# A change to a kernel

A Trainium2 kernel in raw Bass. Each change is traced through the code before it is run; then its result is given, and at the end why.

## The inputs

From the reference program:

~~~python
kernel_name = 'mk_seq_postln_d1_jaxref_r8_e00cc0'
~~~

The reference program's inputs, by name, type and shape:

~~~text
L0_attn_hidden_states: float32 [16, 256, 128]
L0_attn_in_w_cls: float32 [384, 128]
L0_attn_in_b_cls: float32 [384]
L0_attn_out_w_cls: float32 [128, 128]
L0_attn_out_b_cls: float32 [128]
L0_attn_in_w_loc: float32 [384, 128]
L0_attn_in_b_loc: float32 [384]
L0_attn_out_w_loc: float32 [128, 128]
L0_attn_out_b_loc: float32 [128]
L0_ffn_gate_w: float32 [64, 128]
L0_ffn_gate_bias: float32 [64]
L0_ffn_We_gate: float32 [64, 128, 64]
L0_ffn_We_up: float32 [64, 128, 64]
L0_ffn_We_down: float32 [64, 64, 128]
L0_ffn_Ws_gate: float32 [128, 64]
L0_ffn_Ws_up: float32 [128, 64]
L0_ffn_Ws_down: float32 [64, 128]
~~~

## The kernel

This version passes the check below. Parts that the changes do not touch are left out, as marked.

~~~python
import numpy as np
import concourse.bass as bass
from concourse import mybir
from contextlib import ExitStack
P = 128
BATCH, SEQ, E = 16, 256, 128
HEADS, DH, WIN = 16, 8, 16
NG, GH = 4, 4
TOK = BATCH * SEQ
NT = SEQ // P
QT = P - 2 * WIN
QN = [QT, QT, SEQ - 2 * QT]
NW = len(QN)
XW = QT * (NW - 1) + P
EXP, F, TOPK, NGRP, TOPG = 64, 64, 8, 8, 4
GS = EXP // NGRP
NPAIR = EXP // 2 + 1
QUARTERS = 4
QTOK = TOK // QUARTERS
SUB = 512
NSUB = QTOK // SUB
NEG = -1e30
EPS = 1e-5
ROUTE_SCALE = 2.5
SM_SCALE = 1.0 / float(np.sqrt(DH))
C_ID = 0
C_MQ = C_ID + P
C_MT = C_MQ + NW * P
C_SELM = C_MT + NW * QT
C_HEAD = C_SELM + NG * P
C_J = C_HEAD + HEADS
C_TOK = C_J + EXP + 2
C_C = C_TOK + NT * P
C_N = C_C + 3
B_QK, B_V, B_O, B_N = 0, 8 * P, 9 * P, 10 * P
W_QK = 0
W_V = W_QK + 8 * P
W_O, W_OC, W_QC, W_KC, W_VC = (W_V + P * n for n in range(1, 6))
W_G = W_VC + P
W_BQC, W_BKC, W_BVC = W_G + EXP, W_G + EXP + 1, W_G + EXP + 2
W_N = W_BVC + 1
def build(nc, x, wsmall, brows, gbias, wexp, consts, out):
    f32, f32r, bf16 = mybir.dt.float32, mybir.dt.float32r, mybir.dt.bfloat16
    ALU, ACT, AX = mybir.AluOpType, mybir.ActivationFunctionType, mybir.AxisListType
    ctx = ExitStack()
    with ctx:
        def sb(name, shape, dt=f32):
            return ctx.enter_context(nc.sbuf_tensor(name, shape, dt))
        def sem(name):
            return ctx.enter_context(nc.semaphore(name))
        def hold(eng):
            eng.sem_inc(holds, 1)
        cst = sb("cst", [P, C_N])
        wts = sb("wts", [P, W_N])
        x1_all = sb("x1_all", [P, TOK // P, E])
        x1Th = sb("x1Th", [P, TOK], f32r)
# ... lines 57 to 65 left out
        brow_r = sb("brow_r", [4, B_N], f32r)
        ones_r = sb("ones_r", [2, SEQ], f32r)
        gb = sb("gb", [P, EXP])
        neg_half = sb("neg_half", [P, 4])
        ident = cst[:, C_ID:C_ID + P]
        head_mask = cst[:, C_HEAD:C_HEAD + HEADS]
        jsel = cst[:, C_J:C_J + EXP + 2]
        c_q, c_k, c_b = (cst[:, C_C + n:C_C + n + 1] for n in range(3))
        xin = sb("xin", [P, 2, NT, E])
        xres = sb("xres", [P, NT, E])
        xT = sb("xT", [P, 2, XW])
        hi4 = sb("hi4", [P, 2 * SEQ], f32r)
        QB = sb("QB", [P, 2, NG, SEQ], f32r)
        KP = sb("KP", [P, 2, NG, XW], f32r)
        V = sb("V", [P, 2, NW, HEADS, 32])
# ... lines 81 to 86 left out
        ctxn = sb("ctxn", [P, NG, GH, DH])
        ctxT = sb("ctxT", [P, SEQ])
        cq = sb("cq", [P, 1])
        qblk = sb("qblk", [P, HEADS])
        cqt = sb("cqt", [P, HEADS])
        cmax = sb("cmax", [HEADS, 2])
        ca = sb("ca", [HEADS, SEQ])
        csum = sb("csum", [HEADS, 2])
        cat = sb("cat", [P, NT, HEADS])
# ... lines 96 to 104 left out
        x1t = sb("x1t", [P, NT, E])
        x1Tf = sb("x1Tf", [P, SEQ])
        th = sb("th", [P, NT, EXP])
        sg = sb("sg", [P, NT, EXP])
# ... lines 109 to 115 left out
        msk = sb("msk", [P, NT, EXP])
        top = sb("top", [P, NT, 8])
        rep = sb("rep", [P, NT, EXP])
        sel = sb("sel", [P, NT, EXP])
        wun = sb("wun", [P, NT, EXP])
        wsum = sb("wsum", [P, NT])
        wrec = sb("wrec", [P, NT])
        wn = sb("wn", [P, NT, EXP])
        wcat = sb("wcat", [P, NT, 2, EXP], f32r)
        wraw = sb("wraw", [P, 3, 3, P])
        wh = sb("wh", [P, 3, 3, P], f32r)
        wl = sb("wl", [P, 3, 3, P], f32r)
        wsel = sb("wsel", [P, 3, 2, F], f32r)
        SG, SU, H = (V[:].rearrange("p i w h c -> p (i w h c)")[:, NSUB * SUB * n:NSUB * SUB * (n + 1)]
                     .rearrange("p (s n) -> p s n", s=NSUB) for n in range(3))
        hh = sb("hh", [P, 3, NSUB, SUB], f32r)
        hl = sb("hl", [P, 3, NSUB, SUB], f32r)
        YT = sb("YT", [P, NSUB, SUB])
        ybuf = Pe[:].rearrange("p r g q -> p (r g q)")[:, 0:NSUB * SUB]
        yr = ybuf.rearrange("p (s t e) -> p s t e", s=NSUB, e=E)
        yst = sb("yst", [P, 4, 6])
        ymv = sb("ymv", [P, 4, 2])
        yve = sb("yve", [P, 4])
        yrs = sb("yrs", [P, 4])
        yo = sb("yo", [P, NSUB, 4, E])
        bank = [ctx.enter_context(nc.psum_tensor(f"bank{n}", [P, 512], f32)) for n in range(8)]
        bkF, bkB = bank[0], bank[1]
        S_bk, ST_bk = bank[2:4], bank[4:6]
        bkT, bkC = bank[6], bank[7]
        bkTb = bkT[:].bitcast(bf16)
        G_bk, U_bk, W_bk, Y_bk = (bank[0], bank[2]), (bank[3], bank[4]), (bank[5], bkB), bank[6:8]
        ld_c, ld_x, ld_r, cst_ok, pool_c = sem("ld_c"), sem("ld_x"), sem("ld_r"), sem("cst_ok"), sem("pool_c")
        xfree = sem("xfree")
        xT_ps, xT_sb = sem("xT_ps"), sem("xT_sb")
        qk_ps, qk_hi, qk_sb = sem("qk_ps"), sem("qk_hi"), sem("qk_sb")
        v_ps, v_sb = sem("v_ps"), sem("v_sb")
        cu_s, cr_s = sem("cu_s"), sem("cr_s")
        s_ps, smax, m_ps, m_sb = sem("s_ps"), sem("smax"), sem("m_ps"), sem("m_sb")
        st_ps, expd, pv_ps, cn, cT_ps = sem("st_ps"), sem("expd"), sem("pv_ps"), sem("cn"), sem("cT_ps")
        b_ps = sem("b_ps")
        wr_s, poolq = sem("wr_s"), sem("poolq")
        clsP, clsA, clsV = sem("clsP"), sem("clsA"), sem("clsV")
        mb_s, backq = sem("mb_s"), sem("backq")
        o_ps, dveq, var_s, pw_s, x1_s = sem("o_ps"), sem("dveq"), sem("var_s"), sem("pw_s"), sem("x1_s")
        x1T_ps, x1T_sb, g_ps, th_s, wc_s, w_ps, wT_s = (sem(n) for n in (
            "x1T_ps", "x1T_sb", "g_ps", "th_s", "wc_s", "w_ps", "wT_s"))
        x1c_s, x1l_s = sem("x1c_s"), sem("x1l_s")
        holds = sem("holds")
        yq = sem("yq")
        ld_w, wh_s, wl_s, wsel_s = sem("ld_w"), sem("wh_s"), sem("wl_s"), sem("wsel_s")
        g_ps2, u_ps, w_b, sg_s, su_s, h_s, hh_s, hl_s, y_ps = (sem(n) for n in (
            "g_ps2", "u_ps", "w_b", "sg_s", "su_s", "h_s", "hh_s", "hl_s", "y_ps"))
        yT_s, yt_ps, yrr, yvar, ypw, yo_s, st_o = (sem(n) for n in (
            "yT_s", "yt_ps", "yrr", "yvar", "ypw", "yo_s", "st_o"))
        block = ctx.enter_context(nc.Block())
        NQ = 4
        NS = NW * GH
        TRIOS = NPAIR // 3
        ATQ, BKQ = 10, 17
        @block.sync
        def _(sp):
            sp.dma_start(cst[:], consts).then_inc(ld_c, 16)
            sp.dma_start(wts[:], wsmall).then_inc(ld_c, 16)
            sp.dma_start(brow[:], brows).then_inc(ld_c, 16)
            sp.dma_start(gb[:], gbias.partition_broadcast(P)).then_inc(ld_c, 16)
            xv = x.rearrange("(b t p) e -> b p t e", t=NT, p=P)
            def load_x(b, u):
                sp.dma_start(xin[:, u], xv[b]).then_inc(ld_x, 16)
            def load_residual(b):
                sp.wait_ge(xfree, b + 1)
                hold(sp)
                sp.dma_start(xres[:], xv[b]).then_inc(ld_r, 16)
            load_x(0, 0)
            sp.wait_ge(ld_x, 16)
            load_x(1, 1)
            sp.dma_start(wraw[:, 0], wexp[0]).then_inc(ld_w, 16)
            load_residual(0)
            with sp.Fori(0, BATCH // 2 - 1) as i:
                for u in range(2):
                    sp.wait_ge(clsV, 14 * i + 7 * u + 6)
                    hold(sp)
                    load_x(2 * i + 2 + u, u)
                    load_residual(2 * i + 1 + u)
            load_residual(BATCH - 1)
            def load(j, n, pair):
                sp.wait_ge(wl_s, n)
                hold(sp)
                sp.wait_ge(ld_w, 16 * n)
                hold(sp)
                sp.dma_start(wraw[:, (j + 1) % 3], wexp[pair]).then_inc(ld_w, 16)
            ov = out.rearrange("(q t p) e -> q p t e", t=SUB // P, p=P)
            def store(q, s):
                i = NSUB * q + s - NSUB
                sp.wait_ge(yo_s, i + 1)
                hold(sp)
                sp.wait_ge(st_o, 16 * i + 32)
                hold(sp)
                sp.dma_start(ov[i], yo[:, s]).then_inc(st_o, 16)
            def load_trio(q, k, stores):
                for j in range(3):
                    load(j, q * NPAIR + 3 * k + j + 1, 3 * k + j + 1)
                    if stores and j < NSUB:
                        store(q, j)
            with sp.Fori(0, TRIOS) as k:
                load_trio(0, k, False)
            with sp.Fori(1, QUARTERS) as q:
                load_trio(q, 0, False)
                load_trio(q, 1, True)
                with sp.Fori(2, TRIOS) as k:
                    load_trio(q, k, False)
            for s in range(NSUB):
                store(QUARTERS, s)
            sp.wait_ge(st_o, 16 * QUARTERS * NSUB + 32)
        @block.gpsimd
        def _(pool):
            pool.memset(ones_r[:].bitcast(f32), 1.0).then_inc(pool_c, 1)
            pool.memset(xT[:], 0.0).then_inc(pool_c, 1)
            pool.memset(KP[:].bitcast(f32), 0.0).then_inc(pool_c, 1)
            pool.memset(V[:], 0.0).then_inc(pool_c, 1)
            pool.memset(negmb[:], 0.0).then_inc(pool_c, 1)
            pool.memset(gtop[:], 3e38).then_inc(pool_c, 1)
            pool.memset(ctxT[:], 0.0).then_inc(pool_c, 1)
            pool.memset(cpad[:], 0.0).then_inc(pool_c, 1)
            pool.memset(neg_half[:], -0.5).then_inc(pool_c, 1)
            pool.sem_inc(x1c_s, 1)
            pool.wait_ge(pool_c, 9)
            pool.memset(V[:, :, :, :, DH:DH + 1], 1.0).then_inc(pool_c, 1)
            pool.wait_ge(pool_c, 10)
            def layernorm1(b):
                pool.wait_ge(var_s, b + 1)
                pool.tensor_tensor(rstd[:], veps[:], neg_half[:, 0:NT], ALU.pow).then_inc(pw_s, 1)
                pool.wait_ge(x1_s, b + 1)
                pool.tensor_copy(x1_all[:, bass.ds(NT * b, NT), :], x1t[:]).then_inc(x1c_s, 1)
            def low_x1(b):
                pool.wait_ge(x1T_sb, 2 * b + 2)
                pool.tensor_tensor(x1Tl[:, bass.ds(SEQ * b, SEQ)], x1Tf[:],
                                   x1Th[:, bass.ds(SEQ * b, SEQ)].bitcast(f32),
                                   ALU.subtract).then_inc(x1l_s, 1)
            def expert_shares(b):
                pool.wait_ge(wr_s, b + 1)
                pool.tensor_tensor(wn[:], wun[:], wrec[:].unsqueeze(2).broadcast_to((P, NT, EXP)),
                                   ALU.mult).then_inc(poolq, 1)
                pool.wait_ge(poolq, 3 * b + 1)
                hold(pool)
                pool.tensor_scalar(wn[:], wn[:], ROUTE_SCALE, None, ALU.mult).then_inc(poolq, 1)
                pool.wait_ge(poolq, 3 * b + 2)
                hold(pool)
                pool.tensor_copy(wcat[:, :, 0], wn[:]).then_inc(poolq, 1)
                pool.wait_ge(poolq, 3 * b + 3)
                pool.tensor_tensor(wcat[:, :, 1], wn[:], wcat[:, :, 0].bitcast(f32), ALU.subtract).then_inc(wc_s, 1)
            def low_part(j, n):
                pool.wait_ge(wh_s, n + 1)
                pool.tensor_tensor(wl[:, j], wraw[:, j], wh[:, j].bitcast(f32), ALU.subtract).then_inc(wl_s, 1)
            def low_hidden(j, s, n):
                pool.wait_ge(hh_s, NSUB * n + s + 1)
                pool.tensor_tensor(hl[:, j, s], H[:, s], hh[:, j, s].bitcast(f32),
                                   ALU.subtract).then_inc(hl_s, 1)
# ... lines 273 to 278 left out
            low_part(0, 0)
            layernorm1(BATCH - 1)
            def trio(q, k, tail, start=False, divide=False):
                for j in range(3):
                    n = q * NPAIR + 3 * k + j
                    if not (start and j == 0):
                        low_hidden((j + 2) % 3, 1, n - 1)
                    low_part((j + 1) % 3, n + 1)
                    low_hidden(j, 0, n)
                    if start and j == 0:
                        low_x1(BATCH - 1)
                    if divide and j == 0:
                        expert_shares(BATCH - 1)
                    if tail and j > 0:
                        inverse_out(q, j - 1)
            def inverse_out(q, s):
                pool.wait_ge(yvar, NSUB * q + s - NSUB + 1)
                pool.tensor_tensor(yrs[:], yve[:], neg_half[:], ALU.pow).then_inc(ypw, 1)
            trio(0, 0, False, start=True)
            trio(0, 1, False, divide=True)
            with pool.Fori(2, TRIOS) as k:
                trio(0, k, False)
            with pool.Fori(1, QUARTERS) as q:
                trio(q, 0, True)
                with pool.Fori(1, TRIOS) as k:
                    trio(q, k, False)
            low_hidden(2, 1, QUARTERS * NPAIR - 1)
            for s in range(NSUB):
                inverse_out(QUARTERS, s)
        @block.scalar
        def _(act):
            act.wait_ge(ld_c, 64)
            act.activation(ident_b[:], ident, ACT.Copy).then_inc(cst_ok, 1)
            act.activation(maskq_b[:].rearrange("p w k -> p (w k)"), cst[:, C_MQ:C_MQ + NW * P], ACT.Copy).then_inc(cst_ok, 1)
            act.activation(maskt_b[:].rearrange("p w k -> p (w k)"), cst[:, C_MT:C_MT + NW * QT], ACT.Copy).then_inc(cst_ok, 1)
            act.activation(selm_b[:].rearrange("p w k -> p (w k)"), cst[:, C_SELM:C_SELM + NG * P], ACT.Copy).then_inc(cst_ok, 1)
            act.activation(tok_r[:].rearrange("p w k -> p (w k)"), cst[0:4, C_TOK:C_TOK + NT * P], ACT.Copy).then_inc(cst_ok, 1)
            act.activation(brow_h[:], brow[:], ACT.Copy).then_inc(cst_ok, 1)
            act.preload_act_table(ACT.Exp)
            act.sem_inc(expd, 2)
            act.sem_inc(cu_s, 1)
            act.sem_inc(cr_s, 1)
            act.sem_inc(th_s, 1)
            act.sem_inc(wT_s, 1)
            act.sem_inc(v_sb, 1)
            def x_rows(b, u):
                act.wait_ge(xT_ps, b + 1)
                act.activation(xT[:, u, WIN:WIN + SEQ], bkF[:, 0:SEQ], ACT.Copy).then_inc(xT_sb, 1)
            def high(b, k):
                act.wait_ge(qk_ps, NQ * b + k + 1)
                act.activation(hi4[:], bkF[:], ACT.Copy).then_inc(qk_hi, 1)
            def values(b, u):
                act.wait_ge(v_ps, b + 1)
                act.activation(V[:, u, :, :, 0:DH],
                               bkF[:, 0:NW * P].rearrange("p (w h d) -> p w h d", w=NW, h=HEADS),
                               ACT.Copy).then_inc(v_sb, 1)
            def max_row(b, t):
                act.wait_ge(m_ps, NW * b + t + 1)
                act.activation(negmT[:, 0:QN[t]], bkTb[:, 0:QN[t]], ACT.Copy).then_inc(m_sb, 1)
            def exps(b, t, groups=range(GH)):
                for r in groups:
                    act.wait_ge(st_ps, NS * b + GH * t + r + 1)
                    act.activation(Pe[:, r, :, 0:QN[t]],
                                   ST_bk[r % 2][:, 0:NG * QN[t]].rearrange("p (g q) -> p g q", g=NG),
                                   ACT.Exp, scale=SM_SCALE).then_inc(expd, 1)
            def context(b, t):
                act.wait_ge(pv_ps, NW * b + t + 1)
                act.activation(cu[:, 0:NG * QN[t]], bkC[:, 0:NG * QN[t]], ACT.Copy).then_inc(cu_s, 1)
            def ctx_rows(b, t):
                act.wait_ge(cT_ps, NW * b + t + 1)
                lo = 1 if t == 0 else 0
                act.activation(ctxT[:, QT * t + lo:QT * t + QN[t]], bkT[:, lo:QN[t]],
                               ACT.Copy).then_inc(cr_s, 1)
            def x1_rows(b):
                act.wait_ge(x1T_ps, b + 1)
                act.activation(x1Tf[:], bkB[:, 0:SEQ], ACT.Copy).then_inc(x1T_sb, 1)
                act.activation(x1Th[:, bass.ds(SEQ * b, SEQ)], bkB[:, 0:SEQ], ACT.Copy).then_inc(x1T_sb, 1)
            def gate_tanh(b):
                act.wait_ge(g_ps, b + 1)
                act.activation(th[:].rearrange("p j e -> p (j e)"), bkB[:, 0:NT * EXP], ACT.Tanh,
                               scale=0.5).then_inc(th_s, 1)
            def route_rows(b):
                act.wait_ge(w_ps, b + 1)
                act.activation(wT_all[:, bass.ds(SEQ * b, SEQ)], bkB[:, 0:SEQ], ACT.Copy).then_inc(wT_s, 1)
            def batch(b, u, back, front):
                max_row(b, 0)
                if front:
                    x_rows(b + 1, 1 - u)
                exps(b, 0, range(0, 2))
                if front:
                    high(b + 1, 0)
                exps(b, 0, range(2, GH))
                max_row(b, 1)
                if back:
                    x1_rows(b - 1)
                    gate_tanh(b - 1)
                act.wait_ge(clsP, 6 * b + 1)
                act.activation(cq[:], bkB[:, 0:1], ACT.Identity, bias=wts[:, W_BQC:W_BQC + 1]).then_inc(clsA, 1)
                context(b, 0)
                exps(b, 1)
                act.wait_ge(clsV, 7 * b + 3)
                act.activation(ca[:], bkB[0:HEADS, 0:SEQ], ACT.Exp, bias=cmax[:, 1:2], scale=SM_SCALE,
                               accum_out=csum[:, 0:1]).then_inc(clsA, 1)
                if front:
                    high(b + 1, 1)
                context(b, 1)
                ctx_rows(b, 0)
                max_row(b, 2)
                if front:
                    high(b + 1, 2)
                exps(b, 2, range(0, 2))
                if front:
                    high(b + 1, 3)
                exps(b, 2, range(2, GH))
                ctx_rows(b, 1)
                if front:
                    values(b + 1, 1 - u)
                context(b, 2)
                ctx_rows(b, 2)
                if back:
                    route_rows(b - 1)
            x_rows(0, 0)
            for k in range(NQ):
                high(0, k)
            values(0, 0)
            batch(0, 0, False, True)
            with act.Fori(0, BATCH // 2 - 1) as i:
                batch(2 * i + 1, 1, True, True)
                batch(2 * i + 2, 0, True, True)
            def high_part(j, n):
                act.wait_ge(ld_w, 16 * n + 16)
                act.wait_ge(y_ps, NSUB * n + 1)
                act.activation(wh[:, j], wraw[:, j], ACT.Copy).then_inc(wh_s, 1)
            high_part(0, 0)
            batch(BATCH - 1, 1, True, False)
            act.preload_act_table(ACT.Silu)
            act.sem_inc(sg_s, 2)
            act.sem_inc(yT_s, 2)
            def hidden(s, n):
                act.wait_ge(g_ps2, NSUB * n + s + 1)
                act.wait_ge(su_s, NSUB * n + s + 1)
                act.activation(SG[:, s], G_bk[s][:], ACT.Silu).then_inc(sg_s, 1)
            def high_hidden(j, s, n):
                act.wait_ge(h_s, NSUB * n + s + 3)
                act.activation(hh[:, j, s], H[:, s], ACT.Copy).then_inc(hh_s, 1)
            def out_rows(q, s):
                act.wait_ge(y_ps, NSUB * q * NPAIR + s + 4)
                act.activation(YT[:, s], Y_bk[s][:], ACT.Copy).then_inc(yT_s, 1)
            def trio(q, k, tail, start=False, route=False):
                for j in range(3):
                    n = q * NPAIR + 3 * k + j
                    hidden(0, n)
                    if tail and j == 0:
                        out_rows(q, 0)
                    if not (start and j == 0):
                        high_hidden((j + 2) % 3, 1, n - 1)
                    high_part((j + 1) % 3, n + 1)
                    hidden(1, n)
                    if start and j < 2:
                        (x1_rows, gate_tanh)[j](BATCH - 1)
                    if tail and j == 0:
                        out_rows(q, 1)
                    high_hidden(j, 0, n)
                    if route and j == 1:
                        route_rows(BATCH - 1)
            trio(0, 0, False, start=True)
            trio(0, 1, False, route=True)
            with act.Fori(2, TRIOS) as k:
                trio(0, k, False)
            with act.Fori(1, QUARTERS) as q:
                trio(q, 0, True)
                with act.Fori(1, TRIOS) as k:
                    trio(q, k, False)
            high_hidden(2, 1, QUARTERS * NPAIR - 1)
            for s in range(NSUB):
                out_rows(QUARTERS, s)
        @block.vector
        def _(dve):
            links = {}
            def link(ins, base, chain):
                links[chain] += 1
                ins.then_inc(chain, 1)
                dve.wait_ge(chain, base + links[chain])
            dve.wait_ge(cst_ok, 6)
            dve.scalar_tensor_tensor(brow_r[:], brow_h[:].bitcast(f32), c_b[0:4], brow[:],
                                     ALU.mult, ALU.add).then_inc(cst_ok, 1)
            dve.wait_ge(pool_c, 10)
            dve.sem_inc(smax, 2)
            dve.sem_inc(cn, 1)
            dve.sem_inc(xfree, 1)
            def rows_of(b, k, u):
                dve.wait_ge(qk_hi, NQ * b + k + 1)
                g = 2 * (k % 2)
                dst, c = (QB[:, u, g:g + 2, :], c_q) if k < 2 else (KP[:, u, g:g + 2, WIN:WIN + SEQ], c_k)
                dve.scalar_tensor_tensor(dst, hi4[:].bitcast(f32).rearrange("p (a s) -> p a s", a=2), c,
                                         bkF[:].rearrange("p (a s) -> p a s", a=2),
                                         ALU.mult, ALU.add).then_inc(qk_sb, 1)
            def maxima(b, t, groups=range(GH)):
                n = QN[t]
                for r in groups:
                    dve.wait_ge(s_ps, NS * b + GH * t + r + 1)
                    dve.tensor_reduce(negm[0:n, t % 2, r], S_bk[r % 2][0:n, :].rearrange("p (g k) -> p g k", g=NG),
                                      AX.X, ALU.max, negate=True).then_inc(smax, 1)
                if groups[-1] < GH - 1:
                    return
                dve.wait_ge(smax, NS * b + GH * (t + 1) + 2)
                link(dve.tensor_copy(negmb[0:n, :, 0:NG], negm[0:n, t % 2]), ATQ * b, dveq)
                dve.tensor_tensor(negmb[0:n, :, NG:2 * NG], negm[0:n, t % 2], negmb[0:n, :, 0:NG],
                                  ALU.subtract).then_inc(mb_s, 1)
            def normalise(b, t):
                n = QN[t]
                cv = bkT[0:n, :].rearrange("p (g r c) -> p g r c", g=NG, r=GH)
                dve.wait_ge(b_ps, NW * b + t + 1)
                link(dve.reciprocal(rec[0:n], cv[:, :, :, DH]), ATQ * b, dveq)
                dve.tensor_tensor(ctxn[0:n], cv[:, :, :, 0:DH],
                                  rec[0:n].unsqueeze(3).broadcast_to((n, NG, GH, DH)), ALU.mult).then_inc(cn, 1)
            def residual(b):
                base = BKQ * b
                dve.wait_ge(o_ps, b + 1)
                dve.wait_ge(ld_r, 16 * b + 16)
                dve.tensor_tensor(rr[:].rearrange("p j e -> p (j e)"), bkB[:, 0:NT * E],
                                  xres[:].rearrange("p j e -> p (j e)"), ALU.add).then_inc(xfree, 1)
                dve.wait_ge(xfree, b + 2)
                for j in range(NT):
                    last = dve.bn_stats(st6[:, j], rr[:, j])
                link(last, base, backq)
                hold(dve)
# ... lines 506 to 509 left out
            def norm1(b):
                dve.wait_ge(pw_s, b + 1)
                dve.wait_ge(x1c_s, b + 1)
                for j in range(NT):
                    last = dve.tensor_scalar(x1t[:, j], rr[:, j], mv[:, j, 0:1], rstd[:, j:j + 1],
                                             ALU.subtract, ALU.mult)
                last.then_inc(x1_s, 1)
            def group_sums(b):
                base = BKQ * b
                dve.wait_ge(th_s, b + 2)
                link(dve.tensor_scalar(sg[:], th[:], 0.5, 0.5, ALU.mult, ALU.add), base, backq)
                link(dve.tensor_tensor(sc[:], sg[:], gb[:].unsqueeze(1).broadcast_to((P, NT, EXP)), ALU.add), base, backq)
                hold(dve)
                for j in range(NT):
                    for a in range(NGRP):
                        last = dve.max(g8[:, j, a], sc[:, j, GS * a:GS * (a + 1)])
                link(last, base, backq)
                link(dve.tensor_tensor(gs[:], g8[:, :, :, 0], g8[:, :, :, 1], ALU.add), base, backq)
# ... lines 528 to 543 left out
            def top_experts(b):
                base = BKQ * b
                hold(dve)
                for j in range(NT):
                    last = dve.max(top[:, j], msk[:, j])
                link(last, base, backq)
                hold(dve)
                for j in range(NT):
                    last = dve.match_replace(rep[:, j], top[:, j], msk[:, j], -3e38)
                link(last, base, backq)
                link(dve.tensor_tensor(sel[:], rep[:], msk[:], ALU.not_equal), base, backq)
                link(dve.tensor_tensor(wun[:], sg[:], sel[:], ALU.mult), base, backq)
            def inverse_sums(b):
                base = BKQ * b
                link(dve.reduce_sum(wsum[:], wun[:], AX.X), base, backq)
                link(dve.tensor_scalar(wsum[:], wsum[:], 1e-20, None, ALU.add), base, backq)
                dve.reciprocal(wrec[:], wsum[:]).then_inc(wr_s, 1)
            def cls_max(b):
                dve.wait_ge(clsP, 6 * b + 3)
                link(dve.tensor_reduce(cmax[:, 0:1], bkB[0:HEADS, 0:SEQ], AX.X, ALU.max, negate=True), ATQ * b, dveq)
                dve.tensor_scalar(cmax[:, 1:2], cmax[:, 0:1], SM_SCALE, None, ALU.mult).then_inc(clsV, 1)
            def cls_probs(b):
                dve.wait_ge(clsA, 2 * b + 2)
                link(dve.reciprocal(csum[:, 1:2], csum[:, 0:1]), ATQ * b, dveq)
                dve.tensor_scalar(ca[:], ca[:], csum[:, 1:2], None, ALU.mult).then_inc(clsV, 1)
            def cls_ctx(b):
                dve.wait_ge(clsP, 6 * b + 6)
                link(dve.tensor_tensor(cmm[:], bkB[:, 0:HEADS], head_mask, ALU.mult), ATQ * b, dveq)
                link(dve.reduce_sum(cctx[:], cmm[:], AX.X), ATQ * b, dveq)
                dve.tensor_tensor(cpad[:, 0:1], cctx[:], wts[:, W_BVC:W_BVC + 1], ALU.add).then_inc(clsV, 1)
            def cls_copy(b, k, dst, cols):
                dve.wait_ge(clsP, 6 * b + k)
                dve.tensor_copy(dst, bkB[:, 0:cols]).then_inc(clsV, 1)
            def batch(b, u, back, front):
                links[dveq] = links[backq] = 0
                maxima(b, 0, range(2, GH))
                maxima(b, 1)
                if back:
                    residual(b - 1)
                    norm1(b - 1)
                if front:
                    rows_of(b + 1, 0, 1 - u)
                maxima(b, 2)
                dve.wait_ge(clsA, 2 * b + 1)
                dve.tensor_scalar(qblk[:], head_mask, cq[:, 0:1], None, ALU.mult).then_inc(clsV, 1)
                if back:
                    group_sums(b - 1)
                cls_copy(b, 2, cqt[:], HEADS)
                normalise(b, 0)
                cls_max(b)
                cls_probs(b)
                if front:
                    rows_of(b + 1, 1, 1 - u)
                if back:
                    keep_groups(b - 1)
                cls_copy(b, 4, cat[:].rearrange("p j h -> p (j h)"), NT * HEADS)
                if front:
                    rows_of(b + 1, 2, 1 - u)
                cls_copy(b, 5, cxb[:], HEADS)
                normalise(b, 1)
                if back:
                    top_experts(b - 1)
                if front:
                    rows_of(b + 1, 3, 1 - u)
                if back:
                    inverse_sums(b - 1)
                cls_ctx(b)
                if front:
                    maxima(b + 1, 0, range(0, 2))
                normalise(b, 2)
                assert links[dveq] == ATQ and links[backq] in (0, BKQ), links
            for k in range(NQ):
                rows_of(0, k, 0)
            maxima(0, 0, range(0, 2))
            batch(0, 0, False, True)
            with dve.Fori(0, BATCH // 2 - 1) as i:
                batch(2 * i + 1, 1, True, True)
                batch(2 * i + 2, 0, True, True)
            batch(BATCH - 1, 1, True, False)
            links[backq] = 0
            residual(BATCH - 1)
            dve.sem_inc(su_s, 2)
            dve.sem_inc(h_s, 2)
            dve.sem_inc(yrr, 2)
            dve.sem_inc(st_o, 32)
            def hidden(s, n, routed, alone=False):
                c = NSUB * n + s
                dve.wait_ge(sg_s, c + 3)
                dve.wait_ge(u_ps, c + 1)
                dve.tensor_tensor(SU[:, s], SG[:, s], U_bk[s][:], ALU.mult).then_inc(su_s, 1)
                dve.wait_ge(su_s, c + 3)
                dve.wait_ge(hl_s, c + 1)
                if routed is None:
                    dve.tensor_copy(H[:, s], SU[:, s]).then_inc(h_s, 1)
                else:
                    dve.wait_ge(w_b, routed + s + 1)
                    dve.tensor_tensor(H[:, s], SU[:, s], W_bk[0 if alone else s][:], ALU.mult).then_inc(h_s, 1)
            YL = 2
            def select(j, pair):
                dve.tensor_copy(wsel[:, (j + 1) % 3], jsel[:, bass.ds(2 * pair, 2)].unsqueeze(2)
                                .broadcast_to((P, 2, F))).then_inc(wsel_s, 1)
            def add_x1(q, s):
                i = NSUB * q + s - NSUB
                dve.wait_ge(yt_ps, i + 1)
                dve.tensor_tensor(yr[:, s], W_bk[s][:].rearrange("p (t e) -> p t e", e=E),
                                  x1_all[:, bass.ds((SUB // P) * i, SUB // P), :], ALU.add).then_inc(yrr, 1)
            def statistics(q, s):
                i = NSUB * q + s - NSUB
                links[yq] = 0
                dve.wait_ge(yrr, i + 3)
                for t in range(SUB // P):
                    last = dve.bn_stats(yst[:, t], yr[:, s, t])
                link(last, YL * i, yq)
                hold(dve)
                for t in range(SUB // P):
                    last = dve.bn_aggr(ymv[:, t], yst[:, t])
                link(last, YL * i, yq)
                dve.tensor_scalar(yve[:], ymv[:, :, 1], EPS, None, ALU.add).then_inc(yvar, 1)
            def finish(q, s):
                i = NSUB * q + s - NSUB
                dve.wait_ge(ypw, i + 1)
                dve.wait_ge(st_o, 16 * i + 16)
                for t in range(SUB // P):
                    last = dve.tensor_scalar(yo[:, s, t], yr[:, s, t], ymv[:, t, 0:1], yrs[:, t:t + 1],
                                             ALU.subtract, ALU.mult)
                last.then_inc(yo_s, 1)
                dve.wait_ge(yo_s, i + 1)
                hold(dve)
            def trio(q, k, alone):
                for j in range(3):
                    for s in range(NSUB):
                        hidden(s, q * NPAIR + 3 * k + j,
                               q * NSUB * (NPAIR - 1) + NSUB * 3 * (k - 1) + NSUB * (j + 2), alone)
                        if s == 0:
                            select(j, 3 * k + j)
                        if alone and j == 0 and s == 0:
                            inverse_sums(BATCH - 1)
            def quarter(q, tail):
                if not tail:
                    norm1(BATCH - 1)
                for s in range(NSUB):
                    hidden(s, q * NPAIR, None)
                    if s == 0:
                        select(0, 0)
                if tail:
                    for s in range(NSUB):
                        add_x1(q, s)
                for j in (1, 2):
                    for s in range(NSUB):
                        hidden(s, q * NPAIR + j, q * NSUB * (NPAIR - 1) + NSUB * (j - 1), not tail)
                        if s == 0:
                            select(j, j)
                        if not tail:
                            for part in (((), (group_sums,)), ((keep_groups,), (top_experts,)))[j - 1][s]:
                                part(BATCH - 1)
                        if tail:
                            (statistics, finish)[s](q, j - 1)
                if not tail:
                    trio(q, 1, True)
                with dve.Fori(1 if tail else 2, TRIOS) as k:
                    trio(q, k, False)
            quarter(0, False)
            with dve.Fori(1, QUARTERS) as q:
                quarter(q, True)
            for s in range(NSUB):
                add_x1(QUARTERS, s)
            for s in range(NSUB):
                statistics(QUARTERS, s)
                finish(QUARTERS, s)
        @block.tensor
        def _(pe):
            def mm(o, a, b_, first, last):
                return pe.matmul(o, a, b_, start=first, stop=last)
            pe.sem_inc(y_ps, 5)
            pe.wait_ge(cst_ok, 7)
            pe.wait_ge(pool_c, 10)
            def x_rows(b, u):
                pe.wait_ge(ld_x, 16 * b + 16)
                pe.wait_ge(v_sb, b + 1)
                for j in range(NT):
                    last = pe.transpose(bkF[:, P * j:P * (j + 1)], xin[:, u, j], ident)
                last.then_inc(xT_ps, 1)
            def project(b, u, k):
                if k == 0:
                    pe.wait_ge(xT_sb, b + 1)
                else:
                    pe.wait_ge(qk_sb, NQ * b + k)
                for m in range(2):
                    blk = 2 * k + m
                    o = bkF[:, SEQ * m:SEQ * (m + 1)]
                    mm(o, brow_r[0:2, B_QK + P * blk:B_QK + P * (blk + 1)], ones_r[:], True, False)
                    last = mm(o, wts[:, W_QK + P * blk:W_QK + P * (blk + 1)], xT[:, u, WIN:WIN + SEQ], False, True)
                last.then_inc(qk_ps, 1)
            def values(b, u):
                pe.wait_ge(qk_sb, NQ * b + NQ)
                for t in range(NW):
                    o = bkF[:, P * t:P * (t + 1)]
                    mm(o, ones_r[:, 0:P], brow_r[0:2, B_V:B_V + P], True, False)
                    last = mm(o, xT[:, u, QT * t:QT * t + P], wts[:, W_V:W_V + P], False, True)
                last.then_inc(v_ps, 1)
            def scores(b, u, t, groups=range(GH)):
                n = QN[t]
                for r in groups:
                    i = NS * b + GH * t + r
                    pe.wait_ge(smax, i + 1)
                    hold(pe)
                    o = S_bk[r % 2]
                    mm(o[0:n, :].rearrange("p (g k) -> p g k", g=NG), ident_b[0:n, 0:n],
                       maskq_b[0:n, t].unsqueeze(1).broadcast_to((n, NG, P)), True, False)
                    for g in range(NG):
                        last = mm(o[0:n, P * g:P * (g + 1)], QB[32 * r:32 * r + 32, u, g, QT * t:QT * t + n],
                                  KP[32 * r:32 * r + 32, u, g, QT * t:QT * t + P], False, g == NG - 1)
                    last.then_inc(s_ps, 1)
            def max_rows(b, t):
                n = QN[t]
                pe.wait_ge(mb_s, NW * b + t + 1)
                if t != 1:
                    pe.wait_ge(cr_s, NW * b + (1 if t == 0 else 2))
                hold(pe)
                pe.transpose(bkTb[:, 0:n], negmb[0:n].rearrange("p r c -> p (r c)"),
                             ident_b[0:n, 0:n]).then_inc(m_ps, 1)
# ... lines 765 to 779 left out
            def pv(b, u, t):
                n = QN[t]
                pe.wait_ge(cu_s, NW * b + t + 1)
                pe.wait_ge(v_sb, b + 2)
                for r in range(GH):
                    pe.wait_ge(expd, NS * b + GH * t + r + 3)
                    for g in range(NG):
                        last = mm(bkC[32 * r:32 * r + 32, n * g:n * (g + 1)],
                                  V[:, u, t, NG * g + r], Pe[:, r, g, 0:n], True, True)
                last.then_inc(pv_ps, 1)
# ... lines 790 to 801 left out
            def ctx_t(b, t):
                n = QN[t]
                pe.wait_ge(cn, NW * b + t + 2)
                hold(pe)
                pe.transpose(bkT[:, 0:n], ctxn[0:n].rearrange("p g r d -> p (g r d)"),
                             ident[0:n, 0:n]).then_inc(cT_ps, 1)
            def out_proj(b):
                pe.wait_ge(cr_s, NW * (b + 1) + 1)
                pe.wait_ge(clsV, 7 * b + 7)
                pe.wait_ge(wT_s, b + 1)
                for j in range(NT):
                    o = bkB[:, P * j:P * (j + 1)]
                    mm(o, tok_r[:, j], brow_r[:, B_O:B_O + P], True, False)
                    if j == 0:
                        mm(o, cpad[:], wts[:, W_OC:W_OC + P], False, False)
                    last = mm(o, ctxT[:, P * j:P * (j + 1)], wts[:, W_O:W_O + P], False, True)
                last.then_inc(o_ps, 1)
            def x1_rows(b):
                pe.wait_ge(x1_s, b + 1)
                for j in range(NT):
                    last = pe.transpose(bkB[:, P * j:P * (j + 1)], x1t[:, j], ident)
                last.then_inc(x1T_ps, 1)
            def gate(b):
                pe.wait_ge(x1T_sb, 2 * b + 2)
                for j in range(NT):
                    last = mm(bkB[:, EXP * j:EXP * (j + 1)], x1Tf[:, P * j:P * (j + 1)],
                              wts[:, W_G:W_G + EXP], True, True)
                last.then_inc(g_ps, 1)
            def route_rows(b, cls):
                pe.wait_ge(wc_s, b + 1)
                if cls:
                    pe.wait_ge(clsV, 7 * b + 14)
                for j in range(NT):
                    last = pe.transpose(bkB[:, P * j:P * (j + 1)],
                                        wcat[:, j].bitcast(f32).rearrange("p a e -> p (a e)"), ident)
                last.then_inc(w_ps, 1)
            def cls_q(b, u):
                pe.wait_ge(th_s, b + 1)
                mm(bkB[:, 0:1], wts[:, W_QC:W_QC + P], xT[:, u, WIN:WIN + 1], True, True).then_inc(clsP, 1)
            def cls_qk(b):
                pe.wait_ge(clsV, 7 * b + 1)
                mm(bkB[:, 0:HEADS], wts[:, W_KC:W_KC + P], qblk[:], True, True).then_inc(clsP, 1)
            def cls_scores(b, u):
                pe.wait_ge(clsV, 7 * b + 2)
                mm(bkB[0:HEADS, 0:SEQ], cqt[:], xT[:, u, WIN:WIN + SEQ], True, False)
                mm(bkB[0:HEADS, 0:SEQ], qblk[:], wts[:, W_BKC:W_BKC + 1].broadcast_to((P, SEQ)),
                   False, True).then_inc(clsP, 1)
            def cls_t(b):
                pe.wait_ge(clsV, 7 * b + 4)
                hold(pe)
                for j in range(NT):
                    last = pe.transpose(bkB[:, HEADS * j:HEADS * (j + 1)], ca[:, P * j:P * (j + 1)],
                                        ident[0:HEADS, 0:HEADS])
                last.then_inc(clsP, 1)
            def cls_mean(b, u):
                pe.wait_ge(clsV, 7 * b + 5)
                for j in range(NT):
                    last = mm(bkB[:, 0:HEADS], xin[:, u, j], cat[:, j], j == 0, j == NT - 1)
                last.then_inc(clsP, 1)
            def cls_ctx(b):
                pe.wait_ge(clsV, 7 * b + 6)
                mm(bkB[:, 0:HEADS], wts[:, W_VC:W_VC + P], cxb[:], True, True).then_inc(clsP, 1)
            def batch(b, u, back, front):
                scores(b, u, 1, range(0, 2))
                if back:
                    out_proj(b - 1)
                max_rows(b, 0)
                scores(b, u, 1, range(2, GH))
                if front:
                    x_rows(b + 1, 1 - u)
                scores_t(b, u, 0, range(0, 2))
                if front:
                    project(b + 1, 1 - u, 0)
                scores_t(b, u, 0, range(2, GH))
                max_rows(b, 1)
                if back:
                    x1_rows(b - 1)
                scores(b, u, 2, range(0, 2))
                if back:
                    gate(b - 1)
                scores(b, u, 2, range(2, GH))
                cls_q(b, u)
                pv(b, u, 0)
                scores_t(b, u, 1, range(0, 2))
                cls_qk(b)
                by_queries(b, 0)
                scores_t(b, u, 1, range(2, GH))
                cls_scores(b, u)
                if front:
                    project(b + 1, 1 - u, 1)
                pv(b, u, 1)
                ctx_t(b, 0)
                cls_t(b)
                if front:
                    project(b + 1, 1 - u, 2)
                max_rows(b, 2)
                cls_mean(b, u)
                by_queries(b, 1)
                scores_t(b, u, 2, range(0, 2))
                if front:
                    project(b + 1, 1 - u, 3)
                scores_t(b, u, 2, range(2, GH))
                ctx_t(b, 1)
                cls_ctx(b)
                if front:
                    values(b + 1, 1 - u)
                pv(b, u, 2)
                if front:
                    scores(b + 1, 1 - u, 0, range(0, 2))
                by_queries(b, 2)
                if front:
                    scores(b + 1, 1 - u, 0, range(2, GH))
                ctx_t(b, 2)
                if back:
                    route_rows(b - 1, True)
            x_rows(0, 0)
            for k in range(NQ):
                project(0, 0, k)
            values(0, 0)
            scores(0, 0, 0)
            batch(0, 0, False, True)
            with pe.Fori(0, BATCH // 2 - 1) as i:
                batch(2 * i + 1, 1, True, True)
                batch(2 * i + 2, 0, True, True)
            batch(BATCH - 1, 1, True, False)
            out_proj(BATCH - 1)
            pe.wait_ge(x1l_s, BATCH // QUARTERS)
            pe.wait_ge(wT_s, BATCH)
            pe.wait_ge(smax, NS * BATCH + 2)
            pe.wait_ge(cn, NW * BATCH + 1)
            def gate_up(j, s, q, n):
                c = NSUB * n + s
                xs = bass.ds(QTOK * q + SUB * s, SUB)
                pe.wait_ge(sg_s, c + 1)
                if s == 0:
                    pe.wait_ge(wl_s, n + 3)
                mm(G_bk[s][:], wh[:, j, 0], x1Th[:, xs], True, False)
                mm(G_bk[s][:], wh[:, j, 0], x1Tl[:, xs], False, False)
                mm(G_bk[s][:], wl[:, j, 0], x1Th[:, xs], False, True).then_inc(g_ps2, 1)
                pe.wait_ge(su_s, c + 1)
                mm(U_bk[s][:], wh[:, j, 1], x1Th[:, xs], True, False)
                mm(U_bk[s][:], wh[:, j, 1], x1Tl[:, xs], False, False)
                mm(U_bk[s][:], wl[:, j, 1], x1Th[:, xs], False, True).then_inc(u_ps, 1)
            def shares(j, s, q, n, tail, alone=False):
                o = W_bk[0] if alone else W_bk[s]
                pe.wait_ge(h_s, NSUB * n + s + (2 if alone else 1))
                if s == 0:
                    pe.wait_ge(wsel_s, n)
                if tail:
                    pe.wait_ge(yrr, NSUB * q + s + 1)
                mm(o[:], wsel[:, j].rearrange("p a f -> p (a f)"),
                   wT_all[:, bass.ds(QTOK * q + SUB * s, SUB)], True, True).then_inc(w_b, 1)
            def down(j, s, q, n, first, last):
                c = NSUB * n + s
                if first:
                    pe.wait_ge(yT_s, NSUB * q + s + 1)
                pe.wait_ge(hh_s, c + 1)
                mm(Y_bk[s][:], wh[:, j, 2], hh[:, j, s], first, False)
                mm(Y_bk[s][:], wl[:, j, 2], hh[:, j, s], False, False)
                pe.wait_ge(hl_s, c + 3)
                mm(Y_bk[s][:], wh[:, j, 2], hl[:, j, s], False, last).then_inc(y_ps, 1)
            def by_tokens(q, s):
                pe.wait_ge(yT_s, NSUB * q + s + 1)
                pe.wait_ge(h_s, NSUB * NPAIR * q + s + 1)
                for t in range(SUB // P):
                    last = pe.transpose(W_bk[s][:, P * t:P * (t + 1)], YT[:, s, P * t:P * (t + 1)], ident)
                last.then_inc(yt_ps, 1)
            def trio(q, k, alone):
                for j in range(3):
                    n = q * NPAIR + 3 * k + j
                    for s in range(NSUB):
                        gate_up(j, s, q, n)
                        shares(j, s, q, n, False, alone)
                        down((j + 2) % 3, s, q, n - 1, False, False)
                    if alone and j == 1:
                        route_rows(BATCH - 1, False)
            def quarter(q, tail):
# ... lines 979 to 987 left out
                for j in (1, 2):
                    for s in range(NSUB):
                        gate_up(j, s, q, n0 + j)
                        if tail and j == 1 and s == 0:
                            by_tokens(q, 1)
                        shares(j, s, q, n0 + j, tail and j == 1, not tail)
                        if not tail and j == 1 and s == 0:
                            gate(BATCH - 1)
                        down(j - 1, s, q, n0 + j - 1, j == 1, False)
                if not tail:
                    trio(q, 1, True)
                    pe.wait_ge(h_s, NSUB * (n0 + 6) + 2)
# ... lines 1000 to 1010 left out
def layouts(a):
    def f(n):
        return np.ascontiguousarray(np.asarray(a[n]))
# ... lines 1014 to 1043 left out
    we[1:NPAIR, :, 2] = f("L0_ffn_We_down").reshape(EXP // 2, P, P)
    return {"x": f("L0_attn_hidden_states").reshape(TOK, E), "wsmall": ws, "brows": br,
            "gbias": f("L0_ffn_gate_bias"), "wexp": we, "consts": constants()}
def constants():
    c = np.zeros((P, C_N), np.float32)
    c[:, C_ID:C_ID + P] = np.eye(P)
    i, j = np.arange(QT)[:, None], np.arange(P)[None]
    for t in range(NW):
        key = QT * t - WIN + j
        ok = (j - i >= 0) & (j - i <= 2 * WIN) & (key >= 1) & (key < SEQ)
        m = np.where(ok, 0.0, NEG)
        c[0:QT, C_MQ + P * t:C_MQ + P * (t + 1)] = m
# ... lines 1056 to 1070 left out
def kernel(**inputs):
    import concourse.bacc as _bacc
    from concourse.bass_utils import run_bass_kernel_spmd as _run
    nc = _bacc.Bacc("TRN2", target_bir_lowering=False, num_devices=1)
    arrays = layouts(inputs)
    args = [nc.dram_tensor(f"in_{n}", a.shape, mybir.dt.float32, kind="ExternalInput").ap()
            for n, a in arrays.items()]
    args.append(nc.dram_tensor("out_0", (TOK, E), mybir.dt.float32, kind="ExternalOutput").ap())
    build(nc, *args)
    r = _run(nc, [{f"in_{n}": a for n, a in arrays.items()}], core_ids=[0])
    return r.results[0]["out_0"].reshape(BATCH, SEQ, E)
~~~

## The check

Each version is built for the chip and then run in the instruction-level simulator with its race detector on. The run must end, and the outputs must be finite and agree with the reference within bounds. A version can fail by a data race, a semaphore race, a deadlock, NaN or inf, wrong values, a read of memory that it has not written, or a refusal by the build. The simulator fills memory that was never written with NaN and refuses most reads of bytes that still belong to an earlier tile. The race detector takes semaphore waits and drains, with what follows from them, as order. Queue order serves between TensorE's matmuls and transposes, except in the row-tile case below; on another engine it does not order a compute instruction's write after an earlier compute instruction's read, whatever the distance. It also counts as data races, when nothing orders them, two engines on one PSUM bank and 32-partition quadrant, reads included; two matmuls from different row tiles of one tiling mode into one bank and quadrant; and two Pool instructions in which different Q7 cores both read or both write the same 16 partitions, the cores being counted from each operand's start partition. A wait on an engine's compute instruction covers its earlier compute instructions. Most reads of SBUF or PSUM bytes last written under another tensor's name are refused, padding included.

## Change 1, to the kernel above

~~~diff
--- before.py
+++ after.py
@@ -144,7 +144,7 @@
         bkT, bkC = bank[6], bank[7]
         bkTb = bkT[:].bitcast(bf16)
         G_bk, U_bk, W_bk, Y_bk = (bank[0], bank[2]), (bank[3], bank[4]), (bank[5], bkB), bank[6:8]
-        ld_c, ld_x, ld_r, cst_ok, pool_c = sem("ld_c"), sem("ld_x"), sem("ld_r"), sem("cst_ok"), sem("pool_c")
+        ld_k, ld_c, ld_x, ld_r, cst_ok, pool_c = sem("ld_k"), sem("ld_c"), sem("ld_x"), sem("ld_r"), sem("cst_ok"), sem("pool_c")
         xfree = sem("xfree")
         xT_ps, xT_sb = sem("xT_ps"), sem("xT_sb")
         qk_ps, qk_hi, qk_sb = sem("qk_ps"), sem("qk_hi"), sem("qk_sb")
@@ -174,8 +174,7 @@
         ATQ, BKQ = 10, 17
         @block.sync
         def _(sp):
-            sp.dma_start(cst[:], consts).then_inc(ld_c, 16)
-            sp.dma_start(wts[:], wsmall).then_inc(ld_c, 16)
+            sp.dma_start(cst[:], consts).then_inc(ld_k, 16)
             sp.dma_start(brow[:], brows).then_inc(ld_c, 16)
             sp.dma_start(gb[:], gbias.partition_broadcast(P)).then_inc(ld_c, 16)
             xv = x.rearrange("(b t p) e -> b p t e", t=NT, p=P)
@@ -186,6 +185,7 @@
                 hold(sp)
                 sp.dma_start(xres[:], xv[b]).then_inc(ld_r, 16)
             load_x(0, 0)
+            sp.dma_start(wts[:], wsmall).then_inc(ld_c, 16)
             sp.wait_ge(ld_x, 16)
             load_x(1, 1)
             sp.dma_start(wraw[:, 0], wexp[0]).then_inc(ld_w, 16)
@@ -307,12 +307,13 @@
                 inverse_out(QUARTERS, s)
         @block.scalar
         def _(act):
-            act.wait_ge(ld_c, 64)
+            act.wait_ge(ld_k, 16)
             act.activation(ident_b[:], ident, ACT.Copy).then_inc(cst_ok, 1)
             act.activation(maskq_b[:].rearrange("p w k -> p (w k)"), cst[:, C_MQ:C_MQ + NW * P], ACT.Copy).then_inc(cst_ok, 1)
             act.activation(maskt_b[:].rearrange("p w k -> p (w k)"), cst[:, C_MT:C_MT + NW * QT], ACT.Copy).then_inc(cst_ok, 1)
             act.activation(selm_b[:].rearrange("p w k -> p (w k)"), cst[:, C_SELM:C_SELM + NG * P], ACT.Copy).then_inc(cst_ok, 1)
             act.activation(tok_r[:].rearrange("p w k -> p (w k)"), cst[0:4, C_TOK:C_TOK + NT * P], ACT.Copy).then_inc(cst_ok, 1)
+            act.wait_ge(ld_c, 48)
             act.activation(brow_h[:], brow[:], ACT.Copy).then_inc(cst_ok, 1)
             act.preload_act_table(ACT.Exp)
             act.sem_inc(expd, 2)
@@ -324,9 +325,11 @@
             def x_rows(b, u):
                 act.wait_ge(xT_ps, b + 1)
                 act.activation(xT[:, u, WIN:WIN + SEQ], bkF[:, 0:SEQ], ACT.Copy).then_inc(xT_sb, 1)
-            def high(b, k):
+            def high(b, k, bk=bkF):
                 act.wait_ge(qk_ps, NQ * b + k + 1)
-                act.activation(hi4[:], bkF[:], ACT.Copy).then_inc(qk_hi, 1)
+                if k > 0:
+                    act.wait_ge(qk_sb, NQ * b + k)
+                act.activation(hi4[:], bk[:], ACT.Copy).then_inc(qk_hi, 1)
             def values(b, u):
                 act.wait_ge(v_ps, b + 1)
                 act.activation(V[:, u, :, :, 0:DH],
@@ -399,7 +402,7 @@
                     route_rows(b - 1)
             x_rows(0, 0)
             for k in range(NQ):
-                high(0, k)
+                high(0, k, bank[k])
             values(0, 0)
             batch(0, 0, False, True)
             with act.Fori(0, BATCH // 2 - 1) as i:
@@ -466,12 +469,12 @@
             dve.sem_inc(smax, 2)
             dve.sem_inc(cn, 1)
             dve.sem_inc(xfree, 1)
-            def rows_of(b, k, u):
+            def rows_of(b, k, u, bk=bkF):
                 dve.wait_ge(qk_hi, NQ * b + k + 1)
                 g = 2 * (k % 2)
                 dst, c = (QB[:, u, g:g + 2, :], c_q) if k < 2 else (KP[:, u, g:g + 2, WIN:WIN + SEQ], c_k)
                 dve.scalar_tensor_tensor(dst, hi4[:].bitcast(f32).rearrange("p (a s) -> p a s", a=2), c,
-                                         bkF[:].rearrange("p (a s) -> p a s", a=2),
+                                         bk[:].rearrange("p (a s) -> p a s", a=2),
                                          ALU.mult, ALU.add).then_inc(qk_sb, 1)
             def maxima(b, t, groups=range(GH)):
                 n = QN[t]
@@ -613,7 +616,7 @@
                 normalise(b, 2)
                 assert links[dveq] == ATQ and links[backq] in (0, BKQ), links
             for k in range(NQ):
-                rows_of(0, k, 0)
+                rows_of(0, k, 0, bank[k])
             maxima(0, 0, range(0, 2))
             batch(0, 0, False, True)
             with dve.Fori(0, BATCH // 2 - 1) as i:
@@ -715,22 +718,20 @@
             def mm(o, a, b_, first, last):
                 return pe.matmul(o, a, b_, start=first, stop=last)
             pe.sem_inc(y_ps, 5)
-            pe.wait_ge(cst_ok, 7)
-            pe.wait_ge(pool_c, 10)
             def x_rows(b, u):
                 pe.wait_ge(ld_x, 16 * b + 16)
                 pe.wait_ge(v_sb, b + 1)
                 for j in range(NT):
                     last = pe.transpose(bkF[:, P * j:P * (j + 1)], xin[:, u, j], ident)
                 last.then_inc(xT_ps, 1)
-            def project(b, u, k):
-                if k == 0:
+            def project(b, u, k, bk=bkF):
+                if k == 0 or bk is not bkF:
                     pe.wait_ge(xT_sb, b + 1)
                 else:
                     pe.wait_ge(qk_sb, NQ * b + k)
                 for m in range(2):
                     blk = 2 * k + m
-                    o = bkF[:, SEQ * m:SEQ * (m + 1)]
+                    o = bk[:, SEQ * m:SEQ * (m + 1)]
                     mm(o, brow_r[0:2, B_QK + P * blk:B_QK + P * (blk + 1)], ones_r[:], True, False)
                     last = mm(o, wts[:, W_QK + P * blk:W_QK + P * (blk + 1)], xT[:, u, WIN:WIN + SEQ], False, True)
                 last.then_inc(qk_ps, 1)
@@ -914,9 +915,12 @@
                 ctx_t(b, 2)
                 if back:
                     route_rows(b - 1, True)
+            pe.wait_ge(ld_k, 16)
             x_rows(0, 0)
+            pe.wait_ge(cst_ok, 7)
+            pe.wait_ge(pool_c, 10)
             for k in range(NQ):
-                project(0, 0, k)
+                project(0, 0, k, bank[k])
             values(0, 0)
             scores(0, 0, 0)
             batch(0, 0, False, True)
~~~

### Trace

1. The diff, hunk by hunk.
 - A new semaphore `ld_k` is added.
 - SP: `cst` now counts on `ld_k`. The `wts` load moves after `load_x(0, 0)`, still on `ld_c`, so `ld_c` still totals 48 from three loads (`brow`, `gb`, `wts`).
 - Act start: `wait_ge(ld_c, 64)` becomes `wait_ge(ld_k, 16)`, with `wait_ge(ld_c, 48)` placed before `brow_h`.
 - Act `high`: gains a bank argument and a wait `qk_sb >= NQ*b + k` for k > 0. Batch 0 reads `bank[k]`.
 - DVE `rows_of`: gains a bank argument. Batch 0 reads `bank[k]`.
 - PE: the waits `cst_ok, 7` and `pool_c, 10` leave the head of the stream and now follow `x_rows(0, 0)`. A `ld_k, 16` wait precedes it. `project(0, 0, k)` writes `bank[k]` and waits for `xT_sb >= 1` only.

2. Load counts. `ld_c` receives 3 × 16 = 48, and the only printed waiter asks for 48, the full total, so all three transfers have landed. The Trainium skill's DMA page says only the full count means that all the data has landed, and warns about two in-flight DMAs sharing one semaphore. Here no intermediate value is waited on. `ld_k` has one DMA and waits of 16. `ld_x` gets its second increment only after `sp.wait_ge(ld_x, 16)`. These counts close.

3. Readers of `cst` and `wts`. Act reads `ident`, the masks and the token rows of `cst` after `ld_k >= 16`. `brow_h` reads `brow` after 48. DVE waits `cst_ok, 6`; the sixth increment is the one on `brow_h`, issued behind the 48 wait, so DVE's use of `c_b`, `brow`, `gb` and `wts` follows all the loads. PE reads `ident` in `x_rows` behind its own `ld_k` wait, and reads `wts` in `project` behind `cst_ok, 7`, the seventh increment being DVE's write of `brow_r`. Nothing is read unwritten here.

4. PE `x_rows(0, 0)`. It waits `ld_k >= 16`, `ld_x >= 16` and `v_sb >= 1`. The last comes from `act.sem_inc(v_sb, 1)`, which Act reaches after its copies. None of these depends on PE, so there is no cycle. It writes `bkF[:, 0:256]`, which nobody has touched yet.

5. What did the moved `pool_c` wait protect? Pool runs `pool.memset(xT[:], 0.0).then_inc(pool_c, 1)` as its second instruction. It covers all of `xT`, [P, 2, 320], including columns 16 to 271 of u = 0. Act's `x_rows(0, 0)` runs `act.wait_ge(xT_ps, 1)`, then writes `xT[:, 0, WIN:WIN + SEQ]`, exactly those columns. Are these two writes ordered? Before the change the chain was memset → `pool_c` 10 → PE wait → transposes → `xT_ps` → Act write.

6. The same chain after the change. PE issues the transposes and increments `xT_ps` before it reaches `pe.wait_ge(pool_c, 10)`. The increment to 1 therefore carries only `ld_k`, `ld_x` and `v_sb`. `v_sb` comes from Act, whose own earlier waits are `ld_k` 16 and `ld_c` 48, both DMA completions from SP. SP waits for nothing from Pool before those loads: the `xT` memset has no counterpart there. Could DVE supply the link? DVE waits `pool_c, 10`, but Act's first wait on a DVE result is `qk_sb >= 1` in `high(0, 1)`, after the `xT` write. Act itself has no `pool_c` wait. No path leads from Pool's memset to Act's write.

7. Could the order hold in the other direction? Pool's memset waits for nothing, so it is not ordered after Act's write either. The two are writes by different engines to the same SBUF bytes with no semaphore path. In time the memset probably finishes first: it is early in Pool's queue, while Act waits for DMAs, table copies and transposes. The values would then be right, but the race detector counts waits and drains, not elapsed time. The left-out Pool lines 273 to 278 come after these memsets and cannot add a wait to Act's stream.

8. Other memset targets. `project(0, 0, 0)` reads `xT` and `ones_r` after PE's `pool_c, 10`. DVE writes `KP` after its own `pool_c, 10`. Act writes `V` in `values(0, 0)` after `v_ps` 1, which follows PE's pool wait. Those close, so `xT` alone lost its cover.

9. New banks at batch 0. PE writes banks 0, 1, 2, 3 for k = 0..3 after `xT_sb >= 1`. For k = 0, bank 0 was last read by Act's `x_rows`, which that increment covers. Act reads `bank[k]` after `qk_ps >= k + 1`, and DVE reads it after `qk_hi >= k + 1`, so Act has finished. PE is working on other banks during those reads. `values(0, 0)` rewrites bank 0 after `qk_sb >= 4`, and `scores(0, 0, 0)` on banks 2 and 3 follows that wait in PE's stream. No bank conflict appears.

10. `hi4` with one buffer. For k = 1 Act rewrites it after `qk_sb >= 1`, so `rows_of(0, 0)` has read it; k = 3 waits for 3. For a middle batch b = 5, k = 2 the wait is `qk_sb >= 22`, which PE's `project` also demands before raising the corresponding `qk_ps`, so it adds no cycle. For k = 0 at b + 1, `values(b)` waited for `qk_sb >= 4b + 4`, so the older reader is done. This closes.

11. Weighing. The load split, the four banks and `hi4` close on their waits. The fault is the wait moved behind `x_rows(0, 0)`: Pool's zeroing of `xT` and Act's copy into the same columns are unordered on every schedule. It is met at the first Act write of `xT`. The forecast is a data race report on `xT`, before any value comparison matters.

Verdict before the run: it fails with a data race (chance of passing: 4 in 100).

### Result

The version failed with a data race.

~~~text
RaceCondition: Single-core race (core 0)
WRITE(xT) without proper synchronization with prior op WRITE(xT) which is Pool instruction #6, but this WRITE is only synchronized with Pool instructions through #4.
Prior Instruction I-324 :  PL Memset out=[dt.float32@xT_set:[[640, 128], [1, 640]]] mode=Const constant=0  update:S[pool_c]++1
Current Instruction I-646 : ACT Activation wait:S[xT_ps]>=1 out=[dt.float32@xT_set+16:[[640, 128], [1, 256]]] in=[dt.float32@bank0_set:[[512, 128], [1, 256]], 0, 1, 0] func=ActivationFunctionType.Copy  update:S[xT_sb]++1
~~~

## Trying a fix

Steps 5 to 7 of the trace found this fault: Pool instruction #6, I-324, is the `xT` memset, and I-646 is Act's copy behind `xT_ps` >= 1. The repair must give that copy Pool's count, so Act waits `pool_c` >= 10; PE's early transposes stay.

~~~diff
--- before.py
+++ after.py
@@ -401,4 +401,5 @@
                 if back:
                     route_rows(b - 1)
+            act.wait_ge(pool_c, 10)
             x_rows(0, 0)
             for k in range(NQ):
~~~

Count 10 is the printed total of `pool_c` and covers the `xT` memset, so the copy follows it. Pool's setup waits only for its own memsets, and Act raises `v_sb` before the new wait, so PE's transposes still start and no cycle forms. `xT_sb` then carries the order on to PE. The remaining risk is a fault in the four-bank start that the early stop hid; the counts of `qk_ps`, `qk_hi` and `qk_sb` close on reading. Chance of passing: 93 in 100.

The patched version passed the check.

The pass confirms the cause: with the `xT` memset ordered before Act's copy, no race is left in the simulator; the patched version was not run on a chip. The patch cures the fault and keeps PE's early transposes. It gives up the overlap of Act's copy with Pool's later memsets, though PE's `project` waits for `pool_c` 10 anyway. The load split and the bank change were not tested alone. The check asks for no other repair.

## Why change 1 failed

Two writes of the same bytes by different engines need a path of waits or drains between them; the check states this. PE's early `pe.wait_ge(pool_c, 10)` gave Act that path indirectly. The Trainium skill's overview calls unsynchronised access to the same memory by independent engines a real hazard. On a chip a late memset would put zeros over x; its early place in Pool's queue makes that unlikely.

The trace in hindsight. The forecast was right. Steps 6 and 7 decided it and hold: one found no path to Pool's memset, the other excluded the reverse order. Recounted: XW is 96 × 2 + 128 = 320, so `xT` has 2 × 320 = 640 elements per partition; the copy covers columns 16 to 271 of u = 0; the middle wait is 4 × 5 + 2 = 22. One slip did not touch the verdict: step 1 says that `ld_c` "still totals 48", but before the change it totalled 64 from four loads, and after it 48 from three. Step 7's remark that the memset "probably finishes first" is a guess about timing, and the verdict does not rest on it. The pass of the patched version agrees, in the simulator, with what steps 2, 3, 9 and 10 say of the load split, the four banks and `hi4`, taken together; none of these was run alone.

To carry over. When a start-up wait is moved later on one engine, list every other engine that was ordered only through it, and check each one's accesses, reads and writes alike, to the buffers whose set-up that wait covered.
